# A change to a kernel

A Trainium2 kernel in raw Bass. Each change is traced through the code before it is run; then its result is given, and at the end why.

## The inputs

From the reference program:

~~~python
kernel_name = 'mk_perceiver_d1_seqx_r4_843d24'
~~~

The reference program's inputs, by name, type and shape:

~~~text
x: float32 [32, 64, 256]
ctx_768: float32 [32, 1601, 192]
L0_xattn_Wq: float32 [256, 1024]
L0_xattn_Wkv: float32 [192, 2048]
L0_xattn_Wproj: float32 [1024, 256]
L0_xattn_bproj: float32 [256]
L0_attn_W_in: float32 [1024, 256]
L0_attn_conv_w: float32 [512, 4]
L0_attn_conv_b: float32 [512]
L0_attn_W_xproj: float32 [33, 512]
L0_attn_A_log: float32 [16]
L0_attn_D_param: float32 [512]
L0_attn_W_out: float32 [256, 512]
L0_ffn_gW1: float32 [256, 256]
L0_ffn_gb1: float32 [256]
L0_ffn_gW2: float32 [8, 256]
L0_ffn_gb2: float32 [8]
L0_ffn_eW1: float32 [8, 1024, 256]
L0_ffn_eb1: float32 [8, 1024]
L0_ffn_eW2: float32 [8, 256, 1024]
L0_ffn_eb2: float32 [8, 256]
~~~

## The kernel

This version passes the check below. Parts that the changes do not touch are left out, as marked.

~~~python
from contextlib import ExitStack
import numpy as np
import concourse.bass as bass
from concourse import mybir
F32 = mybir.dt.float32
F16 = mybir.dt.float16
ALU = mybir.AluOpType
ACT = mybir.ActivationFunctionType
AX_X = mybir.AxisListType.X
P = 128
B, T, C = 32, 64, 256
J, CTX = 1601, 192
# ... lines 13 to 15 left out
NPAIR = B // 2
JT = J // P
JR = J - JT * P
JN = JT + 1
C1 = CTX - P
SCALE = DK ** -0.5
EPS = 1e-5
DI, DS, DC = 512, 16, 4
KD = DI // P
XD = 2 * DS + 1
E, DFF = 8, 1024
# ... lines 27 to 30 left out
class LayerNorm:
    def __init__(self, nc, ctx, tag, X, ident, psum, xT, nhalf, xn=None, room=None):
        def sb(name, shape):
            return ctx.enter_context(nc.sbuf_tensor(f"{tag}_{name}", shape, F32))
        def sem(name):
            return ctx.enter_context(nc.semaphore(f"{tag}_{name}"))
# ... lines 37 to 51 left out
    def statistics(self, dve):
# ... lines 53 to 59 left out
        dve.tensor_tensor(self.diff[:, :], st[:, :, 1], st[:, :, 4], ALU.subtract).then_inc(self.stats_done, 1)
# ... lines 61 to 74 left out
    def pair_factors(self, dve, cols, done):
        st = self.stats
        diff, var, mean, rstd = (v[:, cols] for v in (self.diff, self.var, self.mean, self.rstd))
        dve.wait_ge(self.stats_done, done)
        dve.tensor_tensor(diff, st[:, cols, 1], st[:, cols, 4], ALU.subtract).then_inc(self.stats_done, 1)
        dve.tensor_tensor(mean, st[:, cols, 1], st[:, cols, 4], ALU.add).then_inc(self.stats_done, 1)
        dve.tensor_tensor(var, st[:, cols, 2], st[:, cols, 5], ALU.add).then_inc(self.stats_done, 1)
        dve.wait_ge(self.stats_done, done + 1)
        dve.scalar_tensor_tensor(rstd, diff, 0.25, diff, ALU.mult, ALU.mult).then_inc(self.stats_done, 1)
        dve.wait_ge(self.stats_done, done + 4)
        dve.tensor_scalar(mean, mean, 0.5, None, ALU.mult).then_inc(self.stats_done, 1)
        dve.scalar_tensor_tensor(diff, var, 1.0 / C, rstd, ALU.mult, ALU.add).then_inc(self.stats_done, 1)
        dve.wait_ge(self.stats_done, done + 6)
# ... lines 88 to 91 left out
    def pair_rows(self, dve, pairs, n):
        dve.wait_ge(self.rstd_done, n)
        for p in pairs:
            if p >= self.slots:
                dve.wait_ge(self.turned, (p - self.slots) // 2 + 1)
            dve.tensor_scalar(self.xn[:, p % self.slots, :], self.X[:, p, :], self.mean[:, p:p + 1], self.rstd[:, p:p + 1],
                              ALU.subtract, ALU.mult).then_inc(self.normed, 1)
# ... lines 99 to 107 left out
    def keep(self, act, g):
        act.wait_ge(self.turned, g + 1)
        act.activation(self.xT[:, :, 2 * g * P:(2 * g + 2) * P].rearrange("p k (n t) -> p k n t", n=2),
                       bank(self.psum, 4 + g % 4).rearrange("p (n k t) -> p k n t", n=2, k=2),
                       ACT.Copy).then_inc(self.kept, 1)
class GateRoom:
    def __init__(self, Q0, sem):
# ... lines 115 to 124 left out
        self.hT = full[:, 0:2048]
        self.eb2r = full[:, 1024:1024 + C]
        self.hi_cut, self.lo_cut = sem("ff_hi_cut"), sem("ff_lo_cut")
        self.wnat_in = [sem(f"wnat_in{n}") for n in range(2)]
        self.whi_in, self.wlo_in = ([sem(f"w{half}_in{n}") for n in range(2)] for half in ("hi", "lo"))
        self.whi, self.wlo = ([full[:, 2048 + 1024 * n + 512 * m:2560 + 1024 * n + 512 * m].bitcast(F16)
                               .rearrange("p (u n) -> p u n", u=8) for n in range(2)] for m in range(2))
class StateSpaceWeights:
# ... lines 133 to 145 left out
    def load(self, nc, sp, a, n):
        if n == 0:
            sp.dma_start(self.Win, a["WinT"].rearrange("(k p) n -> p k n", p=P)).then_inc(self.loaded, 16)
        elif n == 1:
            sp.dma_start(self.Wx, a["Wx"].rearrange("(k p) n -> p k n", p=P)).then_inc(self.loaded, 16)
            sp.dma_start(self.spread, a["spread"]).then_inc(self.loaded, 16)
        elif n == 2:
# ... lines 153 to 160 left out
def build(nc, a, out):
    with ExitStack() as top:
        def sem(name):
            return top.enter_context(nc.semaphore(name))
        def tensor_in(ctx):
            def sb(name, shape, dt=F32):
                return ctx.enter_context(nc.sbuf_tensor(name, shape, dt))
            return sb
        sb = tensor_in(top)
        psum = top.enter_context(nc.psum_tensor("psum", [P, 8 * 512], F32))
        X = sb("X", [P, NPAIR, C])
        ident = sb("ident", [P, P])
        nhalf = sb("nhalf", [P, NPAIR])
        xT = sb("xT", [P, 2, B * T + 2 * PAIR_TOK])
        XS = nc.dram_tensor("x_rows", (B * T, C), F32, kind="Internal").ap()
        with ExitStack() as mid:
            Q0 = tensor_in(mid)("Q0", [P, 4, 2, H * T], F16)
            ss = StateSpaceWeights(Q0, sem)
            attention(nc, a, sem, tensor_in, psum, X, ident, nhalf, xT, Q0, ss)
            room = GateRoom(Q0, sem)
            state_space(nc, a, sem, tensor_in, psum, X, ident, nhalf, xT, XS, ss, room)
            experts(nc, a, out, sem, tensor_in, psum, X, ident, nhalf, xT, room)
def attention(nc, a, sem, tensor_in, psum, X, ident, nhalf, xT, Q0, ss):
    with ExitStack() as ctx:
        sb = tensor_in(ctx)
        Wq16 = sb("Wq16", [P, 2, 2, H * DK], F16)
        xh = sb("xh", [P, 2, 2, 2 * PAIR_TOK], F16)
        WkD = sb("WkD", [P, 2, HP, 2, 2 * P], F16)
        Wv16 = sb("Wv16", [P, 2, HP, 2, P], F16)
        Wp16 = sb("Wp16", [P, 2, HP, C], F16)
        qT = sb("qT", [P, HP, 2, PAIR_TOK], F16)
        Q = [Q0, sb("Q1", [P, 4, 2, H * T], F16)]
        yN = [sb(f"yN{i}", [P, JN, 2 * CTX], F16) for i in range(2)]
        yT = [sb(f"yT{i}", [P, 3, J + 1], F16) for i in range(2)]
        JH = 801
        PIECES, RING = 8, 3
        stage = [sb(f"stage{i}", [P, JH]) for i in range(RING)]
# ... lines 198 to 207 stand in the diff
        R = [sb(f"R{i}", [P, 2, 4, PAIR_TOK], F16) for i in range(2)]
        mx = sb("mx", [P, 4])
        nb = sb("nb", [P, 2])
        den = sb("den", [P, 4])
        rden = sb("rden", [P, 4])
        bpr = sb("bpr", [P, C])
        Wk32 = Q[1][:, :, :, :].rearrange("p s b n -> p (s b n)").bitcast(F32)
        WvS = Wk32[:, 0:HP * 3 * P].rearrange("p (g s n) -> p g s n", g=HP, s=3)
        Wpr = yN[1][:, :, :].rearrange("p n c -> p (n c)")[:, 0:2 * HP * C].bitcast(F32).rearrange("p (g c) -> p g c", g=HP)
        Wq32 = OT[:, :, :, :, :].rearrange("p g b s n -> p (g b s n)").bitcast(F32)[:, 0:2 * H * DK].rearrange("p (k n) -> p k n", k=2)
        xn = xT[:, :, B * T:]
        ln = LayerNorm(nc, ctx, "ln1", X, ident, psum, xT, nhalf, xn)
        shift = sb("shift", [P, NPAIR])
        shifted = sem("shifted")
        ln2 = LayerNorm(nc, ctx, "ln2", X, ident, psum, xT, nhalf, xn)
        XN2 = [v.bitcast(F32)[:, 0:9 * C].rearrange("p (n c) -> p n c", c=C)
               for v in (yN[0][:, :, :].rearrange("p n c -> p (n c)"), yT[0][:, :, :].rearrange("p s j -> p (s j)"))]
        x_in, x_rest, w_in, wk_in, bias_in = sem("x_in"), sem("x_rest"), sem("w_in"), [sem("wk_in0"), sem("wk_in1")], sem("bias_in")
        wq_hi, wq_lo, rows_hi, rows_kept = sem("wq_hi"), sem("wq_lo"), sem("rows_hi"), sem("rows_kept")
        half_set, wk_hi, wk_lo, x_biased = sem("half_set"), sem("wk_hi"), sem("wk_lo"), sem("x_biased")
        wpr_in, wvs_in = sem("wpr_in"), sem("wvs_in")
        wvp_done, wvp_hi, wvp_kept = sem("wvp_done"), sem("wvp_hi"), sem("wvp_kept")
        SB = 223
        psS = psum[:, SB:SB + J]
        CHUNKS = [(max(0, 512 * c - SB), min(J, 512 * (c + 1) - SB)) for c in range(4)]
        psP = bank(psum, 4, C)
        psT = bank(psum, 5)
        psO = bank(psum, 6)
        psM = bank(psum, 7)
        wk_flat = WkD[:, :, :, :, :].rearrange("p w g h n -> p w (g h n)")
        CUTS = HP // 2
        def fold_bank(n):
            return bank(psum, 4 + n % 3).rearrange("p (g c) -> p g c", c=C)
        def folded(w, n):
            g = 2 * (n % CUTS)
            return Wp16[:, w, g:g + 2, :] if n < CUTS else Wv16[:, w, g:g + 2, :, :].rearrange("p g s n -> p g (s n)")
        def steps(p):
            return (0, 1, 2, 3, 5, 6, 7, 8, 9, 10) if p else (4, 5, 6, 7, 8, 9, 10, 11, 13, 14)
        loaded = [sem(f"loaded{i}") for i in range(RING)]
        hi_cut = sem("hi_cut")
        piece_cut = sem("piece_cut")
        pad_set = sem("halves_padded")
        scored = sem("scored")
        maxed = sem("maxed")
        biased = sem("biased")
        expd = sem("expd")
# ... lines 254 to 259 stand in the diff
        olo_kept = sem("olo_kept")
        normed = sem("normed")
        o_hi = sem("o_hi")
        o_kept = sem("o_kept")
        o_turned = [sem(f"o_turned{i}") for i in range(2)]
        valued = sem("valued")
        r_hi = sem("r_hi")
        r_kept = sem("r_kept")
        q_done = sem("q_done")
        q_hi = sem("q_hi")
        q_kept = sem("q_kept")
        qk_done = sem("qk_done")
        qk_hi = sem("qk_hi")
        qk_lo = sem("qk_lo")
        projected = sem("projected")
        x_added = sem("x_added")
        NT = 16 * NPAIR
        BEHIND = 2
        def place(G):
            p, t = divmod(G, 16)
# ... lines 280 to 286 stand in the diff
            return slice(0, JH) if part % 2 == 0 else slice(JH, J)
        block = ctx.enter_context(nc.Block())
        @block.sync
        def _(sp):
            def load(K):
                be, part = divmod(K, PIECES)
                s, done = stage[K % RING], loaded[K % RING]
                yt, yn = a["ctxT"][be], a["ctxN"][be]
                if K >= RING:
                    sp.wait_ge(piece_cut, K - RING + 1)
                if part < 2:
                    cols = half_cols(part)
                    sp.dma_start(s[:, 0:cols.stop - cols.start], yt[0:P, cols]).then_inc(done, 16)
                elif part < 4:
                    cols = half_cols(part)
                    sp.dma_start(s[0:C1, 0:cols.stop - cols.start], yt[P:CTX, cols]).then_inc(done, 16)
                    sp.dma_start(s[C1:P, 0:cols.stop - cols.start], yt[P:CTX, cols]).then_inc(done, 16)
                elif part < 7:
                    m = 4 * (part - 4)
# ... lines 306 to 311 stand in the diff
            sp.dma_start(ident[:, :], a["ident"]).then_inc(x_in, 16)
            Wk4 = Wk32.rearrange("p (g h n) -> p g h n", g=HP, h=2)
            for g in (0, 4):
                if g:
                    load(0)
                for h2 in range(2):
                    for half in (slice(0, DK), slice(DK, P)):
                        sp.dma_start(Wk4[half, g:g + 4, h2, :], a["WkS"][h2 * DK:(h2 + 1) * DK, g:g + 4, h2, :]).then_inc(wk_in[g // 4], 16)
            for K in range(1, RING):
                load(K)
            sp.dma_start(bpr[:, :], a["bproj"].partition_broadcast(P)).then_inc(bias_in, 16)
            sp.dma_start(Wpr, a["Wproj"].rearrange("(g p) n -> p g n", p=P)).then_inc(wpr_in, 16)
            load(RING)
            sp.wait_ge(wk_lo, HP)
            sp.dma_start(WvS, a["WvS"]).then_inc(wvs_in, 16)
# ... lines 327 to 333 stand in the diff
                if p:
                    sp.wait_ge(valued, 2 * (p - 1) + tt // 4 + 1)
                sp.dma_start_transpose(OT[:, tt, b, :, :], Oh[G % 2][:, :]).then_inc(o_turned[G % 2], 16)
            for G in range(NT + BEHIND + 1):
                if G < NT:
# ... lines 339 to 349 stand in the diff
                elif G < NT - 4:
                    if G == B * PIECES - PIECES - 2:
                        sp.wait_ge(scored, 2 * 16 * (NPAIR - 1))
                    n = G - (B * PIECES - PIECES - 2)
                    if n < 4:
                        ss.load(nc, sp, a, n)
        @block.gpsimd
        def _(pool):
            def cut(K):
                be, part = divmod(K, PIECES)
                s, N_, T_ = stage[K % RING], yN[be % 2], yT[be % 2]
                if be == 1 and part == 4:
                    pool.wait_ge(wvp_done, CUTS)
                if be >= 2 and part == 0:
                    pool.wait_ge(scored, 2 * HP * (be - 1))
                if be >= 2 and part == 4:
                    pool.wait_ge(summed, HP * (be - 1))
                pool.wait_ge(loaded[K % RING], loaded_by(K))
                if part < 4:
                    cols = half_cols(part)
# ... lines 370 to 390 stand in the diff
                pool.tensor_tensor(norm.rstd[:, cols], norm.var[:, cols], nhalf[:, cols], ALU.pow).then_inc(norm.rstd_done, 1)
            factor(ln, 1, slice(0, 2))
            for K in range(PIECES):
                cut(K)
            cut(PIECES)
            for G in range(NT):
                p, t = divmod(G, 16)
                if t == 8:
                    if p == 0:
                        pool.wait_ge(bias_in, 16)
                    pool.wait_ge(ln.normed, 2 * (p // 2) + 2)
                    pool.tensor_tensor(X[:, p, :], X[:, p, :], bpr[:, :], ALU.add).then_inc(x_biased, 1)
                if G == 7:
                    factor(ln, 2, slice(2, NPAIR))
                if G == NT - 6:
                    factor(ln2, 1, slice(0, NPAIR - 1))
                pool.wait_ge(hi_kept, G + 1)
                if G >= 2:
                    pool.wait_ge(lo_turned[G % 2], 16 * (G // 2))
                pool.tensor_tensor(pl[G % 2][:, 0:J], prob[G % 2], ph[G % 2][:, 0:J], ALU.subtract).then_inc(lo_kept, 1)
                if G + PIECES + 1 < B * PIECES:
                    cut(G + PIECES + 1)
            factor(ln2, 2, slice(NPAIR - 1, NPAIR))
        @block.tensor
        def _(pe):
            def q_half(pair, half, ps=psM):
                for g in range(4):
                    for n, (w, x, k) in enumerate([(0, 0, 0), (0, 0, 1), (0, 1, 0), (0, 1, 1), (1, 0, 0), (1, 0, 1)]):
# ... lines 419 to 431 left out
            def score(G):
                p, t, b, tt = place(G)
                if tt == 0:
                    pe.wait_ge(piece_cut, PIECES * (G // HP) + 4)
                if t == 0:
                    pe.wait_ge(qk_lo, HP * (p + 1) if p else 4)
                if p == 0 and 4 <= t < HP:
                    pe.wait_ge(qk_lo, t + 1)
                if G:
                    pe.wait_ge(expd, G)
                for c in (0, 3, 1, 2):
                    lo, hi = CHUNKS[c]
                    rows = slice(0, C1) if c < 2 else slice(C1, P)
                    pe.matmul(psS[:, lo:hi], Q[p % 2][rows, 3, b, tt * P:(tt + 1) * P], yT[b][rows, 1, lo:hi],
                              start=True, stop=False)
                for c in range(4):
                    lo, hi = CHUNKS[c]
                    for n, (q, y) in enumerate([(0, 0), (1, 1), (0, 2), (2, 0)]):
                        ins = pe.matmul(psS[:, lo:hi], Q[p % 2][:, q, b, tt * P:(tt + 1) * P],
                                        yT[b][:, y, lo:hi], start=False, stop=(n == 3))
                    if c in (1, 3):
                        ins.then_inc(scored, 1)
            def gather(G):
                b = G // HP % 2
                if G % HP == 0:
                    pe.wait_ge(piece_cut, PIECES * (G // HP + 1))
                if G:
                    pe.wait_ge(normed, G)
                else:
# ... lines 461 to 471 stand in the diff
                    pe.wait_ge(o_turned[i], 8 * (16 * p + HP + 4 * half + 4))
                for j in range(4):
                    g = 4 * half + j
                    for i, (s, w, part) in enumerate([(0, 0, 0), (2, 0, 0), (0, 1, 0), (1, 0, 1), (1, 1, 1)]):
                        for h2 in range(2):
                            cols = slice(h2 * DK, h2 * DK + DK)
                            ins = pe.matmul(psM[cols, j * P:(j + 1) * P].rearrange("p (b t) -> p b t", b=2),
                                            Wv16[:, w, g, part, cols], OT[:, g, :, s, cols], start=(i == 0), stop=(i == 4))
                ins.then_inc(valued, 1)
            def project(n):
                p, half = divmod(n, 2)
                pe.wait_ge(r_kept, n + 1)
                if half == 0 and p:
                    pe.wait_ge(x_added, p)
                for j in range(4):
                    for m, (o, w) in enumerate([(0, 0), (0, 1), (1, 0)]):
                        ins = pe.matmul(psP, R[half][:, o, j, :], Wp16[:, w, 4 * half + j, :],
                                        start=(half == j == m == 0), stop=(half == 1 and j == 3 and m == 2))
                ins.then_inc(projected, 1)
            def turn_rows(g):
                pe.wait_ge(ln.normed, 2 * g + 2)
                for n in range(2):
                    for k in range(2):
                        ins = pe.transpose(psM[:, (2 * n + k) * P:(2 * n + k + 1) * P], xn[:, n, k * P:(k + 1) * P], ident[:, :])
                ins.then_inc(ln.turned, 1)
            def turn_next(g):
                pe.wait_ge(ln2.normed, 2 * g + 2)
                if g == 0:
                    pe.wait_ge(expd, NT)
# ... lines 501 to 539 left out
            for G in range(NT + BEHIND + 5):
                p, t = divmod(G, 16)
                if G < NT:
                    score(G)
                if BEHIND <= G < NT + BEHIND:
                    gather(G - BEHIND)
                for g in {NT + 1: range(4), NT + 3: range(4, 7), NT + 6: range(7, 8)}.get(G, ()):
# ... lines 547 to 567 left out
                if t == 15 and G < NT:
# ... lines 569 to 575 left out
                if t in steps(p) and p + 1 < NPAIR:
# ... lines 577 to 582 left out
                    elif i < 3:
# ... lines 584 to 591 left out
                        q_half(p + 1, i)
                    else:
                        qk_group(i - 2)
        @block.scalar
        def _(act):
            def q_copy(n, ps=psM):
                half = n % 2
                act.wait_ge(q_done, n + 1)
                for h2 in range(2):
                    rows = slice(DK * h2, DK * h2 + DK)
                    ins = act.activation(qT[rows, 4 * half:4 * half + 4, h2, :], ps[rows, :].rearrange("p (g t) -> p g t", g=4),
                                         ACT.Copy)
                ins.then_inc(q_hi, 1)
            def qk_high(n, ps=psM):
                p, g = divmod(n, HP)
                act.wait_ge(qk_done, n + 1)
                for c in range(2):
                    ins = act.activation(Q[p % 2][:, c, :, 2 * g * T:(2 * g + 2) * T].rearrange("p b (h t) -> p h b t", h=2),
                                         ps[:, 2 * c * P:(2 * c + 2) * P].rearrange("p (h b t) -> p h b t", h=2, b=2),
                                         ACT.Copy)
                ins.then_inc(qk_hi, 1)
            def exponentials(G):
                act.wait_ge(biased, G + 1)
                if G >= 2:
                    act.wait_ge(lo_kept, G - 1)
                act.activation(prob[G % 2], psS, ACT.Exp, bias=nb[:, G % 2:G % 2 + 1], scale=SCALE,
                               accum_out=den[:, G % 4:G % 4 + 1]).then_inc(expd, 1)
            def sum_low(G):
# ... lines 620 to 625 stand in the diff
                    act.wait_ge(o_turned[G % 2], 16 * (G // 2))
                act.activation(Oh[G % 2][:, 0:CTX], psT[:, 0:CTX], ACT.Copy).then_inc(o_hi, 1)
            def r_high(n):
                act.wait_ge(valued, n + 1)
                if n >= 2:
                    act.wait_ge(projected, n - 1)
                act.activation(R[n % 2][:, 0, :, :], psM.rearrange("p (g t) -> p g t", g=4), ACT.Copy).then_inc(r_hi, 1)
            def keep_next(g):
                act.wait_ge(ln2.turned, g + 1)
                act.activation(xT[:, :, 2 * g * P:(2 * g + 2) * P].rearrange("p k (n t) -> p k n t", n=2),
                               bank(psum, g % 4).rearrange("p (n k t) -> p k n t", n=2, k=2), ACT.Copy).then_inc(ln2.kept, 1)
            def normal_rows(g):
                act.wait_ge(shifted, 1)
                act.wait_ge(ln.turned, g)
                for n in range(2):
                    pair = 2 * g + n
                    act.activation(xn[:, n, :], X[:, pair, :], ACT.Identity, bias=shift[:, pair:pair + 1],
                                   scale=ln.rstd[:, pair:pair + 1]).then_inc(ln.normed, 1)
            def keep_rows(g):
                act.wait_ge(ln.turned, g + 1)
                act.activation(xh[:, 0, :, :].rearrange("p k (n t) -> p k n t", n=2),
                               psM.rearrange("p (n k t) -> p k n t", n=2, k=2), ACT.Copy).then_inc(rows_hi, 1)
# ... lines 648 to 653 stand in the diff
                act.activation(Wq16[:, 0, :, w], Wq32[:, :, w], ACT.Copy).then_inc(wq_hi, 1)
            def wk_high(half):
                w = slice(2048 * half, 2048 * half + 2048)
                act.wait_ge(wk_in[half], 64)
                act.activation(wk_flat[:, 0, w], Wk32[:, w], ACT.Copy).then_inc(wk_hi, 1)
            wk_high(0)
            keep_rows(0)
            for half in range(2):
                q_copy(half, bank(psum, half))
            for g in range(4):
                qk_high(g, bank(psum, (2 + g) % 4))
            wk_high(1)
            for G in range(NT + BEHIND + 5):
                p, t = divmod(G, 16)
                if G < NT:
                    exponentials(G)
                if BEHIND + 1 <= G < NT + BEHIND + 1:
                    o_high(G - BEHIND - 1)
                for g in {NT + 2: range(4), NT + 3: range(4, 7), NT + 6: range(7, 8)}.get(G, ()):
# ... lines 673 to 678 stand in the diff
                if G < 4:
                    qk_high(G + 4)
                if t == 4 and p:
                    r_high(2 * p - 1)
                if t == 11 and p % 2 == 0 and p + 2 < NPAIR:
                    normal_rows(p // 2 + 1)
                if t == 12 and p % 2 == 0 and p + 2 < NPAIR:
                    keep_rows(p // 2 + 1)
                if t == 15 and G < NT:
                    r_high(2 * p)
                if t in steps(p) and p + 1 < NPAIR:
                    i = steps(p).index(t)
                    if i < 2:
                        q_copy(2 * p + 2 + i)
                    else:
                        qk_high(HP * (p + 1) + i - 2)
        @block.vector
        def _(dve):
            def q_low(n, ps=psM):
                half = n % 2
                dve.wait_ge(q_hi, n + 1)
                for h2 in range(2):
                    rows, other = slice(DK * h2, DK * h2 + DK), slice(DK - DK * h2, P - DK * h2)
                    ins = dve.tensor_tensor(qT[other, 4 * half:4 * half + 4, h2, :], ps[rows, :].rearrange("p (g t) -> p g t", g=4),
                                            qT[rows, 4 * half:4 * half + 4, h2, :], ALU.subtract)
                ins.then_inc(q_kept, 1)
            def qk_low(n, ps=psM):
                p, g = divmod(n, HP)
                dve.wait_ge(qk_hi, n + 1)
                for c in range(2):
                    hi, lo = (Q[p % 2][:, s, :, 2 * g * T:(2 * g + 2) * T].rearrange("p b (h t) -> p h b t", h=2)
                              for s in (c, 2 + c))
                    ins = dve.tensor_tensor(lo, ps[:, 2 * c * P:(2 * c + 2) * P].rearrange("p (h b t) -> p h b t", h=2, b=2),
                                            hi, ALU.subtract)
                ins.then_inc(qk_lo, 1)
            def maximum(G):
                m = 2 * (G % 2)
                for n, (lo, hi) in enumerate([(0, JH), (JH, J)]):
                    dve.wait_ge(scored, 2 * G + n + 1)
                    dve.tensor_reduce(mx[:, m + n:m + n + 1], psS[:, lo:hi], AX_X, ALU.max).then_inc(maxed, 1)
# ... lines 719 to 721 left out
            def high(G):
                dve.wait_ge(expd, G + 1)
                if G >= 2:
                    dve.wait_ge(hi_turned[G % 2], 16 * (G // 2))
                dve.tensor_copy(ph[G % 2][:, 0:J], prob[G % 2]).then_inc(hi_kept, 1)
# ... lines 727 to 729 left out
            def normalise(G):
# ... lines 731 to 733 left out
                dve.scalar_tensor_tensor(psT[:, 0:CTX], psO[:, 0:CTX], rden[:, G % 4:G % 4 + 1], Olo[:, :], ALU.mult,
                                         ALU.add).then_inc(normed, 1)
            def o_low(G):
                o = Oh[G % 2]
                dve.wait_ge(o_hi, G + 1)
                dve.tensor_tensor(o[:, CTX:2 * P], psT[:, P:CTX], o[:, P:CTX], ALU.subtract)
                dve.tensor_tensor(o[:, 2 * P:], psT[:, 0:P], o[:, 0:P], ALU.subtract).then_inc(o_kept, 1)
            def r_low(n):
                dve.wait_ge(r_hi, n + 1)
                dve.tensor_tensor(R[n % 2][:, 1, :, :], psM.rearrange("p (g t) -> p g t", g=4), R[n % 2][:, 0, :, :],
                                  ALU.subtract).then_inc(r_kept, 1)
# ... lines 745 to 747 left out
            def factors(norm, cols, done):
                st = norm.stats
                diff, var, mean, rstd = (v[:, cols] for v in (norm.diff, norm.var, norm.mean, norm.rstd))
                dve.wait_ge(norm.stats_done, done)
                dve.tensor_tensor(diff, st[:, cols, 1], st[:, cols, 4], ALU.subtract).then_inc(norm.stats_done, 1)
                dve.tensor_tensor(mean, st[:, cols, 1], st[:, cols, 4], ALU.add).then_inc(norm.stats_done, 1)
                dve.tensor_tensor(var, st[:, cols, 2], st[:, cols, 5], ALU.add).then_inc(norm.stats_done, 1)
                dve.wait_ge(norm.stats_done, done + 1)
                dve.scalar_tensor_tensor(rstd, diff, 0.25, diff, ALU.mult, ALU.mult).then_inc(norm.stats_done, 1)
                dve.wait_ge(norm.stats_done, done + 4)
                dve.tensor_scalar(mean, mean, 0.5, None, ALU.mult).then_inc(norm.stats_done, 1)
                dve.scalar_tensor_tensor(diff, var, 1.0 / C, rstd, ALU.mult, ALU.add).then_inc(norm.stats_done, 1)
                dve.wait_ge(norm.stats_done, done + 6)
                dve.tensor_scalar(var, diff, EPS, None, ALU.add).then_inc(norm.var_done, 1)
            def next_rows(pairs):
                for pair in pairs:
                    dve.tensor_scalar(XN2[pair // 9][:, pair % 9, :], X[:, pair, :], ln2.mean[:, pair:pair + 1],
                                      ln2.rstd[:, pair:pair + 1], ALU.subtract, ALU.mult).then_inc(ln2.normed, 1)
            def row_stats(pairs):
                for pair in pairs:
                    dve.bn_stats(ln.stats[:, pair, :], X[:, pair, :]).then_inc(ln.stats_done, 1)
            def rows_low(g):
                dve.wait_ge(rows_hi, g + 1)
                hi, lo = (xh[:, h, :, :].rearrange("p k (n t) -> p k n t", n=2) for h in range(2))
                dve.tensor_tensor(lo, psM.rearrange("p (n k t) -> p k n t", n=2, k=2), hi, ALU.subtract).then_inc(rows_kept, 1)
            def wq_low(half):
                w = slice(512 * half, 512 * half + 512)
                dve.wait_ge(wq_hi, half + 1)
                dve.tensor_tensor(Wq16[:, 1, :, w], Wq32[:, :, w], Wq16[:, 0, :, w], ALU.subtract).then_inc(wq_lo, 1)
            def row_shifts():
                dve.wait_ge(ln.rstd_done, 2)
                cols = slice(2, NPAIR)
                dve.scalar_tensor_tensor(shift[:, cols], ln.mean[:, cols], -1.0, ln.rstd[:, cols], ALU.mult,
                                         ALU.mult).then_inc(shifted, 1)
            def first_rows():
                dve.wait_ge(ln.rstd_done, 1)
                for n in range(2):
                    pair = n
                    dve.tensor_scalar(xn[:, n, :], X[:, pair, :], ln.mean[:, pair:pair + 1], ln.rstd[:, pair:pair + 1],
                                      ALU.subtract, ALU.mult).then_inc(ln.normed, 1)
            def wk_low(g):
                w = slice(512 * g, 512 * g + 512)
                dve.wait_ge(wk_hi, g // 4 + 1)
                dve.tensor_tensor(wk_flat[:, 1, w], Wk32[:, w], wk_flat[:, 0, w], ALU.subtract).then_inc(wk_lo, 1)
            def fold_low(n):
# ... lines 793 to 800 stand in the diff
            wq_low(0)
            first_rows()
            wq_low(1)
            for g in range(4):
                wk_low(g)
                if g == 0:
                    rows_low(0)
            q_low(0, bank(psum, 0))
            q_low(1, bank(psum, 1))
            for g in range(4):
                qk_low(g, bank(psum, (2 + g) % 4))
            for g in range(4, HP):
                wk_low(g)
            for G in range(NT + BEHIND + 5):
                p, t = divmod(G, 16)
                if G < NT:
                    maximum(G)
                    if G == 6:
                        factors(ln, slice(2, NPAIR), NPAIR + 6)
                    if G == 8:
                        row_shifts()
                    if G == NT - 8:
                        factors(ln2, slice(0, NPAIR - 1), NPAIR - 1)
                    high(G)
                    reciprocal(G)
                if BEHIND + 1 <= G < NT + BEHIND + 1:
                    o_low(G - BEHIND - 1)
                if G == NT + 1:
                    dve.wait_ge(ln2.rstd_done, 1)
                    dve.wait_ge(lo_kept, NT)
                    dve.wait_ge(scored, 2 * NT)
                    dve.wait_ge(summed, NT - 1)
                    next_rows(range(8))
                if G == NT + 3:
                    next_rows(range(8, NPAIR - 1))
                if BEHIND <= G < NT + BEHIND:
# ... lines 837 to 846 left out
                if t == 15 and G < NT:
# ... lines 848 to 864 left out
                if G == NT + 6:
# ... lines 866 to 869 left out
def state_space(nc, a, sem, tensor_in, psum, X, ident, nhalf, xT, XS, ss, room):
# ... lines 871 to 873 left out
    GB = P // DS
# ... lines 875 to 879 left out
    with ExitStack() as ctx:
        sb = tensor_in(ctx)
        xD = sb("xD", [P, KD, B * T])
        zs = sb("zs", [P, KD, B * T])
        Xtm = sb("Xtm", [P, NG * TB, DI], F16)
        ABC = sb("ABC", [P, 3, NG, T])
        sel = sb("sel", [P, 8, P], F16)
# ... lines 887 to 896 left out
        with ExitStack() as cs:
            sbs = tensor_in(cs)
            Win, Wx, spread, cw, cb, ident16 = ss.Win, ss.Wx, ss.spread, ss.cw, ss.cb, ss.ident16
            xd = sbs("xd", [XR, 2, NG, GB, T], F16)
            spread16 = sbs("spread16", [XR, 3, WIN], F16)
# ... lines 902 to 904 left out
            x16 = sbs("x16", [P, KD, TB, 2, 8 * GB], F16)
# ... lines 906 to 923 left out
            pad_set = sem("pad_set")
            block = cs.enter_context(nc.Block())
            @block.sync
            def _(sp):
                sp.dma_start(XS.rearrange("(n p) c -> p n c", p=P), X[:, :, :]).then_inc(x_stored, 16)
                by_batch = a["sel"].rearrange("(h t b) s m -> h b t s m", h=2, b=GB)
                for h in range(2):
                    for b in range(GB):
                        lo = 64 * h + 8 * b
                        sp.dma_start(sel[lo:lo + 8, :, :], by_batch[h, b]).then_inc(sel_in, 16)
# ... lines 934 to 937 left out
            def low(engine, g, tiles):
                engine.wait_ge(x_hi, g + 1)
                for k in tiles:
                    v = x16[:, k, :, :, :].rearrange("p c h (b t) -> p h b c t", b=GB)
                    ins = engine.tensor_tensor(v[:, 1], xs[g % 2][:, k, :].rearrange("p (b c t) -> p b c t", b=GB, c=TB),
                                               v[:, 0], ALU.subtract)
                ins.then_inc(x_lo, 1)
            @block.tensor
            def _(pe):
# ... lines 947 to 961 left out
                def turn(g, q):
                    half = bank(psum, 1 + q % 3).bitcast(F16)
# ... lines 964 to 979 left out
                def spread_dbl(part):
                    gs = PARTS[part]
                    for q in range(3):
                        for b in range(GB):
                            lo = (GB - 1 - b) * DS
                            for h in range(2):
                                ins = pe.matmul(psum[:, 2048 + q * NG * T + gs.start * T:2048 + q * NG * T + gs.stop * T],
                                                spread16[:, q, lo:lo + P], xd[:, h, gs, b, :],
# ... lines 988 to 1011 left out
            def _(act):
                act.wait_ge(ss_in, 128)
                act.wait_ge(pad_set, 1)
                def copy_x(g):
# ... lines 1016 to 1018 left out
                    act.activation(xpad[:, :, :, DC - 1:],
                                   psum[:, 0:2048].rearrange("p (k b t) -> p k b t", k=KD, b=GB),
                                   ACT.Copy).then_inc(x_copied, 1)
                def copy_abc(part):
                    gs = PARTS[part]
                    act.wait_ge(abc_done, part + 1)
                    act.activation(ABC[:, :, gs, :], psum[:, 2048:2048 + 3 * NG * T].rearrange("p (q g t) -> p q g t", q=3, g=NG)[:, :, gs, :],
                                   ACT.Copy).then_inc(abc_kept, 1)
                def dt_exponential(part):
                    cols = slice(PARTS[part].start * T, PARTS[part].stop * T)
                    act.wait_ge(dt_step, 16 * part + 1)
                    act.activation(w[1][:, cols], w[0][:, cols], ACT.Exp).then_inc(dt_exp, 1)
                def decays(part):
                    gs = PARTS[part]
                    act.wait_ge(dt_step, 16 * part + 16)
# ... lines 1034 to 1036 left out
                act.activation(spread16[:, :, :], spread[:, :, :], ACT.Copy).then_inc(spread_set, 1)
                for g in range(NG + 1):
# ... lines 1039 to 1046 left out
                    if g:
                        for q in range(4):
                            if q == 3:
                                act.wait_ge(xd_done, g)
                                act.activation(xd[:, 0, g - 1, :, :].rearrange("p b t -> p (b t)"), psum[0:XR, 0:GT],
                                               ACT.Copy).then_inc(xd_hi, 1)
                            act.wait_ge(x_turned, 4 * (g - 1) + q + 1)
                            act.activation(Xtm[:, (g - 1) * TB + 2 * q:(g - 1) * TB + 2 * q + 2, :].rearrange("p a c -> p (a c)"),
                                           bank(psum, 1 + q % 3).bitcast(F16), ACT.Copy).then_inc(xtm_kept, 1)
# ... lines 1056 to 1063 left out
                    if g < NG:
                        act.wait_ge(xs_done, g + 1)
                        for k in range(KD):
                            ins = act.activation(x16[:, k, :, 0, :].rearrange("p c (b t) -> p b c t", b=GB),
                                                 xs[g % 2][:, k, :].rearrange("p (b c t) -> p b c t", b=GB, c=TB), ACT.Copy)
                        ins.then_inc(x_hi, 1)
                        for k in range(KD):
                            act.activation(xD[:, k, g * GT:(g + 1) * GT], xs[g % 2][:, k, :], ACT.Copy, scale=Dp[:, k:k + 1])
# ... lines 1072 to 1076 left out
            def _(pool):
                pool.memset(xpad[:, :, :, 0:DC - 1], 0.0).then_inc(pad_set, 1)
# ... lines 1079 to 1081 left out
            def _(dve):
# ... lines 1083 to 1088 left out
                def small_low(g):
                    dve.wait_ge(xd_hi, g + 1)
                    hi, lo = (xd[:, h, g, :, :].rearrange("p b t -> p (b t)") for h in range(2))
                    dve.tensor_tensor(lo, psum[0:XR, 0:GT], hi, ALU.subtract).then_inc(xd_kept, 1)
                def step_sizes(part, between=None):
                    gs = PARTS[part]
                    v = [x[:, gs.start * T:gs.stop * T] for x in w]
                    dve.wait_ge(abc_kept, part + 1)
                    step(dve.tensor_scalar(v[0], ABC[:, 2, gs, :].rearrange("p g t -> p (g t)"), 0.0, None, ALU.min))
                    dve.wait_ge(dt_exp, 2 * part + 1)
# ... lines 1099 to 1122 left out
                    if part == 0:
# ... lines 1124 to 1129 left out
                    assert n[0] == 16 * part + 16
# ... lines 1131 to 1163 left out
        wcut = [[h2[2 * n + m][:, :].bitcast(F16) for m in range(2)] for n in range(2)]
# ... lines 1165 to 1272 left out
        def _(act):
            def copy_sums(f):
# ... lines 1275 to 1277 left out
                act.activation(ysb[f % 2][:, :], psY[f % 2], ACT.Copy).then_inc(ysb_kept, 1)
            for t in range(T):
                for g in range(NG):
                    act.wait_ge(clipped, NG * t + g + 1)
                    act.activation(h1[g][:, :], hs[g][(t + 1) % 2][:, :], ACT.Copy,
# ... lines 1283 to 1418 left out
def cut_weights(pool, room, wnat, cut, st):
    nat = wnat.rearrange("p e (v q h a) -> p v h q e a", v=4, q=4, h=2)
    hi, lo = (c.rearrange("p (v h q e a) -> p v h q e a", v=4, h=2, q=4, e=E) for c in cut)
    for v in range(4):
        for h in range(2):
            pool.tensor_copy(hi[:, v, h], nat[:, v, h]).then_inc(room.hi_cut, 1)
    pool.wait_ge(room.hi_cut, 8 * st + 8)
    for v in range(4):
        for h in range(2):
            pool.tensor_tensor(lo[:, v, h], nat[:, v, h], hi[:, v, h], ALU.subtract).then_inc(room.lo_cut, 1)
def turn_weights(sp, room, cut, st):
    sp.wait_ge(room.hi_cut, 8 * st + 8)
# ... lines 1431 to 1433 left out
def experts(nc, a, out, sem, tensor_in, psum, X, ident, nhalf, xT, room):
    NQ = T // 4
    with ExitStack() as ctx:
        sb = tensor_in(ctx)
# ... lines 1438 to 1440 left out
        wcut = [[sb(f"w{half}{n}", [P, 8 * P], F16)[:, :] for half in ("hi", "lo")] for n in range(2)]
        whi, wlo = room.whi, room.wlo
        hT = room.hT
        Gbd = [sb(f"Gbd{n}", [P, T, 4], F16) for n in range(2)]
        Gexp = sb("Gexp", [P, T, B], F16)
        eb1s = sb("eb1s", [P, DFF], F16)
        eb2s = sb("eb2s", [P, C], F16)
        first = sb("first", [P, 4])
        ghi = sb("ghi", [P, T], F16)
        glo = sb("glo", [P, T], F16)
# ... lines 1451 to 1489 left out
        def mixed_in(n, pair):
            lo = 1024 * mix_banks(n, pair)
            return psum[:, lo:lo + 1024].rearrange("p (g t a) -> p t g a", g=4, a=4)
# ... lines 1493 to 1519 left out
        def _(pe):
# ... lines 1521 to 1544 left out
            def apply1(ob, q):
# ... lines 1546 to 1554 left out
                elif r == 0 and ob:
# ... lines 1556 to 1572 left out
            def apply2(ob, q):
# ... lines 1574 to 1589 left out
                for j in range(4):
                    t = 4 * q + j
                    ins = pe.matmul(ps[32 * j:32 * j + 32, :], hT[:, t * B:(t + 1) * B], W2[:, t, :],
# ... lines 1593 to 1595 left out
            def keep_clock(n):
                for _ in range(2 * n):
                    pe.matmul(apply_bank(2)[:, 0:256], ident[:, :].bitcast(F16)[:, 0:P], Gbd[0][:, :, :].rearrange("p t a -> p (t a)"),
# ... lines 1599 to 1604 left out
            for half in range(2 * FT + 1):
                ob, second = divmod(half, 2)
                for k in range(8):
# ... lines 1608 to 1617 left out
                    elif ob:
# ... lines 1619 to 1624 left out
        def _(act):
            def keep_mixed(st, v):
                n = 4 * st + v
                act.wait_ge(mixed[0], n + 1)
                act.activation(mixed_out(st, 2 * v), mixed_in(n, 0), ACT.Copy).then_inc(kept[0], 1)
            def keep_pre(ob, G):
# ... lines 1631 to 1633 left out
                act.activation(hpre[G % 2], apply_bank(G), ACT.Copy).then_inc(hpre_kept, 1)
            def keep_turned(ob, G):
                act.wait_ge(h_turned, 4 * ob + G + 1)
                act.activation(hT[:, 512 * G:512 * G + 512], apply_bank(G), ACT.Relu).then_inc(h_kept, 1)
            for half in range(2 * FT + 1):
                ob, second = divmod(half, 2)
                for k in range(8):
# ... lines 1641 to 1648 left out
                    elif ob and k == 0:
# ... lines 1650 to 1652 left out
        def _(dve):
# ... lines 1654 to 1663 left out
            def bias_rows(n):
# ... lines 1665 to 1669 left out
                else:
                    dve.wait_ge(eb_done, n)
                    dve.tensor_tensor(s[64:96, :], r[64:96, :], s[64:96, :], ALU.subtract).then_inc(eb_done, 1)
# ... lines 1673 to 1682 left out
            dve.tensor_tensor(glo[:, :], g32[:, :], ghi[:, :], ALU.subtract).then_inc(g_step, 1)
# ... lines 1684 to 1700 left out
def kernel(**inputs):
# ... lines 1702 to 1706 left out
    wk, wv = (w.T.reshape(HP, 2, DK, CTX) for w in (Wkv[:, :HD], Wkv[:, HD:]))
    WkS = np.zeros((2, DK, HP, 2, 2 * P), np.float32)
    WvS = np.zeros((2, DK, HP, 3, P), np.float32)
    for h2 in range(2):
        k, v = wk[:, h2].transpose(1, 0, 2), wv[:, h2].transpose(1, 0, 2)
        WkS[h2, :, :, h2, :CTX] = k
        WkS[h2, :, :, h2, CTX:] = k[:, :, P:]
# ... lines 1714 to 1725 left out
    arrays = {
# ... lines 1727 to 1729 left out
        "ctxN": ctx[:, :JT * P].reshape(B, JT, P, CTX).transpose(0, 2, 1, 3),
        "ctxR": ctx[:, JT * P:],
# ... lines 1732 to 1749 left out
~~~

## The check

Each version is built for the chip and then run in the instruction-level simulator with its race detector on. The run must end, and the outputs must be finite and agree with the reference within bounds. A version can fail by a data race, a semaphore race, a deadlock, NaN or inf, wrong values, a read of memory that it has not written, or a refusal by the build. The simulator fills memory that was never written with NaN and refuses most reads of bytes that still belong to an earlier tile. The race detector takes semaphore waits and drains, with what follows from them, as order. Queue order serves between TensorE's matmuls and transposes, except in the row-tile case below; on another engine it does not order a compute instruction's write after an earlier compute instruction's read, whatever the distance. It also counts as data races, when nothing orders them, two engines on one PSUM bank and 32-partition quadrant, reads included; two matmuls from different row tiles of one tiling mode into one bank and quadrant; and two Pool instructions in which different Q7 cores both read or both write the same 16 partitions, the cores being counted from each operand's start partition. A wait on an engine's compute instruction covers its earlier compute instructions. Most reads of SBUF or PSUM bytes last written under another tensor's name are refused, padding included.

## Change 1, to the kernel above

~~~diff
--- before.py
+++ after.py
@@ -198,10 +198,11 @@
         xT_flat = xT[:, :, :].rearrange("p k t -> p (k t)")
         halves = xT_flat[:, B * T + 2 * PAIR_TOK:].bitcast(F16)
         prob = [xT_flat[:, 0:J], sb("prob", [P, J])[:, :]]
-        ph = [halves[:, 0:JN * P], sb("ph", [P, JN * P], F16)[:, :]]
-        pl = [halves[:, JN * P:2 * JN * P], sb("pl", [P, JN * P], F16)[:, :]]
-        hT = [sb(f"hT{i}", [P, JN, P], F16) for i in range(2)]
-        lT = [sb(f"lT{i}", [P, JN, P], F16) for i in range(2)]
+        TAIL, KEY = JT * P, JN * P
+        ph = [halves[:, 0:KEY], sb("ph", [P, KEY], F16)[:, :]]
+        pl = [halves[:, KEY:2 * KEY + P], sb("pl", [P, KEY + P], F16)[:, :]]
+        hT = [sb(f"hT{i}", [P, JT, P], F16) for i in range(2)]
+        lT = [sb(f"lT{i}", [P, JN + 1, P], F16) for i in range(2)]
         Olo = sb("Olo", [P, CTX])
         Oh = [sb(f"Oh{i}", [P, 3 * P], F16) for i in range(2)]
         OT = sb("OT", [P, HP, 2, 3, P], F16)
@@ -254,6 +255,8 @@
         recip = sem("recip")
         hi_kept = sem("hi_kept")
         lo_kept = sem("lo_kept")
+        tail_kept = sem("tail_kept")
+        rows_clear = sem("tail_rows_clear")
         hi_turned = [sem(f"hi_turned{i}") for i in range(2)]
         lo_turned = [sem(f"lo_turned{i}") for i in range(2)]
         summed = sem("summed")
@@ -280,7 +283,9 @@
             b, tt = divmod(t, HP)
             return p, t, b, tt
         def transfers(part):
-            return 2 if part in (2, 3) else 1
+            return {2: 2, 3: 2, 7: 3}.get(part, 1)
+        def high_cuts(K):
+            return K + 1 + (K + 1) // PIECES
         def loaded_by(K):
             return 16 * sum(transfers(k % PIECES) for k in range(K % RING, K + 1, RING))
         def half_cols(part):
@@ -306,6 +311,8 @@
                     sp.dma_start(s[:, 0:4 * CTX].rearrange("p (m c) -> p m c", c=CTX), yn[:, m:m + 4, :]).then_inc(done, 16)
                 else:
                     sp.dma_start(s[0:JR, 0:CTX], a["ctxR"][be]).then_inc(done, 16)
+                    sp.dma_start(s[JR:P, 0:CTX], a["ctxR"][be][0:P - JR, :]).then_inc(done, 16)
+                    sp.dma_start(s[96:98, CTX:2 * CTX], a["ctxR"][be][JR - 2:JR, :]).then_inc(done, 16)
             rows = a["x"].rearrange("(n p) c -> p n c", p=P)
             sp.dma_start(X[:, 0:2, :], rows[:, 0:2, :]).then_inc(x_in, 16)
             sp.dma_start(Wq32, a["Wq"].rearrange("(k p) n -> p k n", p=P)).then_inc(w_in, 16)
@@ -327,7 +334,7 @@
             sp.dma_start(X[:, 2:, :], rows[:, 2:, :]).then_inc(x_rest, 16)
             for K in range(RING + 1, PIECES + 2):
                 load(K)
-            sp.wait_ge(pad_set, 4)
+            sp.wait_ge(pad_set, 2)
             def turn_o(G):
                 p, t, b, tt = place(G)
                 sp.wait_ge(o_kept, G + 1)
@@ -339,11 +346,12 @@
                     if G >= 2:
                         sp.wait_ge(summed, G - 1)
                     sp.wait_ge(hi_kept, G + 1)
-                    sp.dma_start_transpose(hT[G % 2][:, :, :], ph[G % 2]).then_inc(hi_turned[G % 2], 16)
+                    sp.dma_start_transpose(hT[G % 2][:, :, :], ph[G % 2][:, 0:TAIL]).then_inc(hi_turned[G % 2], 16)
                 if G > BEHIND:
                     turn_o(G - BEHIND - 1)
                 if G < NT:
                     sp.wait_ge(lo_kept, G + 1)
+                    sp.wait_ge(tail_kept, G + 1)
                     sp.dma_start_transpose(lT[G % 2][:, :, :], pl[G % 2]).then_inc(lo_turned[G % 2], 16)
                 if G + PIECES + 2 < B * PIECES:
                     load(G + PIECES + 2)
@@ -370,21 +378,29 @@
                     v = s[:, 0:cols.stop - cols.start]
                     if part < 2:
                         pool.tensor_copy(T_[:, 0, cols], v).then_inc(hi_cut, 1)
-                        pool.wait_ge(hi_cut, K + 1)
+                        pool.wait_ge(hi_cut, high_cuts(K))
                         pool.tensor_tensor(T_[:, 2, cols], v, T_[:, 0, cols], ALU.subtract).then_inc(piece_cut, 1)
                     else:
                         pool.tensor_copy(T_[:, 1, cols], v).then_inc(hi_cut, 1)
-                        pool.wait_ge(hi_cut, K + 1)
+                        pool.wait_ge(hi_cut, high_cuts(K))
                         low = slice(C1, P) if part == 2 else slice(0, C1)
                         pool.tensor_tensor(T_[low, 1, cols], v[low, :], T_[low, 1, cols], ALU.subtract).then_inc(piece_cut, 1)
                         if part == 2:
                             pool.wait_ge(piece_cut, K + 1)
+                elif part < 7:
+                    m = 4 * (part - 4)
+                    v = s[:, 0:4 * CTX].rearrange("p (m c) -> p m c", c=CTX)
+                    pool.tensor_copy(N_[:, m:m + 4, 0:CTX], v).then_inc(hi_cut, 1)
+                    pool.wait_ge(hi_cut, high_cuts(K))
+                    pool.tensor_tensor(N_[:, m:m + 4, CTX:], v, N_[:, m:m + 4, 0:CTX], ALU.subtract).then_inc(piece_cut, 1)
                 else:
-                    m, w, r = 4 * (part - 4), (4, 4, 4, 1)[part - 4], JR if part == 7 else P
-                    v = s[0:r, 0:w * CTX].rearrange("p (m c) -> p m c", c=CTX)
-                    pool.tensor_copy(N_[0:r, m:m + w, 0:CTX], v).then_inc(hi_cut, 1)
-                    pool.wait_ge(hi_cut, K + 1)
-                    pool.tensor_tensor(N_[0:r, m:m + w, CTX:], v, N_[0:r, m:m + w, 0:CTX], ALU.subtract).then_inc(piece_cut, 1)
+                    if be < 2:
+                        pool.wait_ge(rows_clear, be + 1)
+                    pool.tensor_copy(N_[:, JT, 0:CTX], s[:, 0:CTX]).then_inc(hi_cut, 1)
+                    pool.wait_ge(hi_cut, high_cuts(K) - 1)
+                    pool.tensor_copy(N_[96:98, JT, CTX:], s[96:98, CTX:2 * CTX]).then_inc(hi_cut, 1)
+                    pool.wait_ge(hi_cut, high_cuts(K))
+                    pool.tensor_tensor(N_[0:JR, JT, CTX:], s[0:JR, 0:CTX], N_[0:JR, JT, 0:CTX], ALU.subtract).then_inc(piece_cut, 1)
             pool.wait_ge(half_set, 1)
             def factor(norm, n, cols):
                 pool.wait_ge(norm.var_done, n)
@@ -461,11 +477,11 @@
                     pe.wait_ge(wvp_kept, 2 * CUTS)
                 pe.wait_ge(hi_turned[G % 2], 16 * (G // 2 + 1))
                 pe.wait_ge(lo_turned[G % 2], 16 * (G // 2 + 1))
-                for n in range(JN):
-                    k = P if n < JT else JR
-                    pe.matmul(psO[:, 0:2 * CTX], hT[G % 2][0:k, n, :], yN[b][0:k, n, :], start=(n == 0), stop=False)
-                    ins = pe.matmul(psO[:, 0:CTX], lT[G % 2][0:k, n, :], yN[b][0:k, n, 0:CTX], start=False, stop=(n == JN - 1))
-                ins.then_inc(summed, 1)
+                for n in range(JT):
+                    pe.matmul(psO[:, 0:2 * CTX], hT[G % 2][:, n, :], yN[b][:, n, :], start=(n == 0), stop=False)
+                    pe.matmul(psO[:, 0:CTX], lT[G % 2][:, n, :], yN[b][:, n, 0:CTX], start=False, stop=False)
+                pe.matmul(psO[:, 0:CTX], lT[G % 2][:, JT, :], yN[b][:, JT, 0:CTX], start=False, stop=False)
+                pe.matmul(psO[:, 0:CTX], lT[G % 2][0:98, JN, :], yN[b][0:98, JT, CTX:], start=False, stop=True).then_inc(summed, 1)
             def values(n):
                 p, half = divmod(n, 2)
                 for i in range(2):
@@ -620,6 +636,14 @@
                 act.wait_ge(summed, G + 1)
                 act.wait_ge(recip, G + 1)
                 act.activation(Olo[:, :], psO[:, CTX:2 * CTX], ACT.Copy, scale=rden[:, G % 4:G % 4 + 1]).then_inc(olo_kept, 1)
+            def tail_high(G):
+                act.wait_ge(hi_kept, G + 1)
+                if G >= 2:
+                    act.wait_ge(lo_turned[G % 2], 16 * (G // 2))
+                lo, hi = pl[G % 2], ph[G % 2]
+                act.activation(lo[:, J:KEY], hi[:, TAIL:TAIL + KEY - J], ACT.Copy)
+                act.activation(lo[:, KEY:KEY + JR], hi[:, TAIL:J], ACT.Copy)
+                act.activation(lo[:, KEY + 96:KEY + 98], hi[:, J - 2:J], ACT.Copy).then_inc(tail_kept, 1)
             def o_high(G):
                 act.wait_ge(normed, G + 1)
                 if G >= 2:
@@ -648,6 +672,7 @@
             def fold_high(n):
                 act.wait_ge(wvp_done, n + 1)
                 act.activation(folded(0, n), fold_bank(n), ACT.Copy).then_inc(wvp_hi, 1)
+            act.wait_ge(pad_set, 2)
             act.wait_ge(w_in, 16)
             for half in range(2):
                 w = slice(512 * half, 512 * half + 512)
@@ -673,6 +698,8 @@
                     keep_next(g)
                 if BEHIND <= G < NT + BEHIND:
                     sum_low(G - BEHIND)
+                if G < NT:
+                    tail_high(G)
                 if G < 2:
                     for n in range(CUTS * G, CUTS * G + CUTS):
                         fold_high(n)
@@ -793,8 +820,10 @@
                 dve.wait_ge(wvp_hi, n + 1)
                 dve.tensor_tensor(folded(1, n), fold_bank(n), folded(0, n), ALU.subtract).then_inc(wvp_kept, 1)
             dve.memset(nhalf[:, :], -0.5).then_inc(half_set, 1)
-            for v in ph + pl:
-                dve.memset(v[:, J:], 0.0).then_inc(pad_set, 1)
+            for v in pl:
+                dve.memset(v[:, KEY + JR:], 0.0).then_inc(pad_set, 1)
+            for v in yN:
+                dve.memset(v[64:96, JT, CTX:], 0.0).then_inc(rows_clear, 1)
             dve.wait_ge(x_in, 32)
             row_stats(range(2))
             factors(ln, slice(0, 2), 2)
~~~

### Trace

Step 1. The hunks in order.
- Buffers: `TAIL`=12·128=1536 and `KEY`=13·128=1664. `pl` grows to 1792 columns, `hT` shrinks to 12 tiles, `lT` grows to 14.
- Semaphores `tail_kept` and `rows_clear` are new.
- `transfers(7)` becomes 3, and `high_cuts(K)` replaces K+1.
- The part 7 load gains two DMAs, into `s[65:128, 0:192]` and `s[96:98, 192:384]`.
- `pad_set` is waited at 2. The high transpose takes `ph[:, 0:1536]`, and the low transpose also waits for `tail_kept`.
- Pool's part 7 cut now has two copies and one subtract.
- `gather` runs 12 tile pairs plus two closing matmuls.
- ACT gains `tail_high` and a first wait on `pad_set`.
- DVE now memsets `pl[:, 1729:]` and `yN[64:96, 12, 192:]`.

Step 2. Is the tail arithmetic the same sum? JR=1601−1536=65, and KEY−J=63. Tile 12 of `lT` is `pl[:, 1536:1664]`: columns 0..64 hold the low tail, and 65..127 hold `hi[:, 1536:1599]`. Tile 12 of `yN` high holds ctxR rows 0..64, then rows 0..62 in partitions 65..127. That gives lo·Yhi for 65 keys and hi·Yhi for keys 0..62. Tile 13 has `hi[:, 1536:1601]` in rows 0..64 against Ylo, zeros in rows 65..95, and `hi[:, 1599:1601]` in rows 96, 97 against `s[96:98, CTX:2*CTX]`, which is ctxR rows 63, 64. Keys 63 and 64 are thereby supplied. Hi·Ylo now lands in columns 0:CTX instead of CTX:2·CTX, and `normalise` adds both halves with the same `rden`. The sum is complete.

Step 3. Is every byte that the closing matmuls read written? `lT[:, 12]` comes from `pl` 1536..1663, with J.. filled by ACT. Tile 13 takes 1664..1728 from ACT, and 1729..1791 from the memset `v[:, KEY + JR:]`, with 1760, 1761 overwritten by ACT. The matmul reads `yN[0:98, 12, CTX:]`: rows 0..64 from the subtract, 64..95 from the memset (row 64 overwritten), 96..97 from Pool's copy. Rows 98..127 are not read. `ph` beyond J is now unwritten, but the transpose stops at 1536 and `tail_high` at J. No NaN source remains there.

Step 4. Memset order against later writers. For `pl`, ACT's first instruction is `act.wait_ge(pad_set, 2)`, and SP waits likewise; both increments are DVE's. For `yN`, `pool.wait_ge(rows_clear, be + 1)` is met at K=7 by one memset and at K=15 by two. `Wpr` occupies `yN[1]` elements 0..4095, while the memset starts at 12·384+192=4800, so the Wproj DMA is untouched.

Step 5. Do the counts on `hi_cut` agree? K=0: 1. K=7: high_cuts=8+1=9; the first copy makes 8 and `high_cuts(K) - 1`=8 waits for exactly it, the second makes 9. K=8: 9+1=10, matching 9+1. K=15: 18, matching 16+2. K=255: 256+32=288, the total. `loaded_by` adds 48 for part 7, matching three DMAs of 16. Reloading a stage waits for `piece_cut` of its former piece, so later increments cannot fill an earlier wait.

Step 6. Pool cores: the copy at partitions 96:98 starts its own core count at 96, so core 0 writes where core 6 wrote in the copy before. The wait at `high_cuts(K) - 1` stands between them and also covers older Pool instructions. The next full-width instruction comes behind `pool.wait_ge(hi_cut, high_cuts(K))`. Such a completion wait between cores is present on both sides.

Step 7. Can ACT's read of `ph` meet DVE's rewrite? `tail_high(G)` waits for `hi_kept` ≥ G+1. DVE's `high(G+2)` writes the same slot after `dve.wait_ge(expd, G + 3)`, whose increment is ACT's `exponentials(G+2)`, issued two iterations after `tail_high(G)`. A wait covers the engine's earlier instructions, so the read is ordered. For G=0: `high(2)` waits for `expd` 3, behind `tail_high(0)`.

Step 8. Can ACT's write of `pl` meet the transpose of two tiles before? For G=2, `lo_turned[0]` ≥ 16; for G=255, `lo_turned[1]` ≥ 2032, the 127 earlier odd transposes. That orders it. Pool writes 0..1600 and ACT 1601 upward, disjoint bytes. The last activation carries `tail_kept` and covers the two before it; SP waits for G+1 before reading all 1792 columns.

Step 9. Does the new edge close a cycle? In iteration G, ACT runs `exponentials(G)`, `o_high(G-3)`, `sum_low(G-2)`, `tail_high(G)`. `sum_low(G-2)` needs gather G−2, hence `lo_turned` of G−2, hence `tail_kept` G−1, given in ACT iteration G−2. `tail_high(G)` needs DVE `high(G)`, which needs `expd` from ACT just before, plus the transpose of G−2. SP's `turn_o(G-3)` needs `o_kept` G−2, from DVE's `o_low(G-3)`, which waits for `o_hi` from ACT's `o_high(G-3)`, and that stands before `tail_high(G)`. At G=0 and 1 `fold_high` comes after `tail_high`, and DVE `high` precedes any fold work in its iteration as far as is printed. `rows_clear` and `pad_set` come at DVE's head. No cycle is found.

Step 10. Reuse of `yN` tile 12 for be ≥ 2: part 4 waits for `summed` ≥ 8·(be−1), at be=2 gathers 0..7, and part 7 follows on Pool. PE reads after `piece_cut` ≥ 8·(be+1), whose last increment is the part 7 subtract behind both copies.

Step 11. Aliases in `xT`. Taking PAIR_TOK as 128, `halves` begins at float 2304 and `pl[0]` ends at half 3456, short of `xn`'s second plane at half 4096. At the end `next_rows` waits for `summed` NT−1, so gather 254 has consumed the last `pl[0]` transpose and, through `tail_kept`, ACT's last read of `ph[0]`, before `keep_next` overwrites them.

Step 12. Operand rules and space. Both transposes have 2-byte data, 128 partitions and multiples of 128 columns; `pl[0]` begins 12544 bytes into `xT`, a multiple of 32. The K=98 matmul starts at partition 0 on both operands. Space: `pl` +256 bytes, `hT` −512, `lT` +512, net +256. With H=16, DK=64, HP=8, the printed tensors come to about 228184 bytes (attention plus X, ident, nhalf, `xT`, Q0, and LayerNorms taken as 640 each). Against 229376 that leaves about 1.1 KiB before padding. This exceeds the skill's roughly 208 KiB net of DMA scratch, but the passing version already did by all but 256 bytes, so the scratch is evidently not deducted here. Two semaphores are added; their total depends on left-out lines.

Step 13. PSUM flags: the first matmul starts the bank and the last has stop on columns 0:CTX, with `summed` on it, all on PE in order. The wide half gets its last write at n=11, covered by the same increment.

Step 14. Nothing found fails. The riskiest new access is ACT's read of `ph` in `tail_high`, closed by DVE's `dve.wait_ge(expd, G + 1)`. Residual doubt lies in the near-full SBUF and the unseen semaphore total. The forecast is a pass.

Verdict before the run: it passes the check (chance of passing: 87 in 100).

### Result

The version passed the check.

## Why change 1 passed

A near version failed with a data race:

~~~text
RaceCondition: Serialization hazard (Pool instruction with Q7 core 4 writing SBUF partitions 64-79 then Pool instruction with Q7 core 0 writing SBUF partitions 64-79): the earlier instruction is Pool instruction #20 and engine Pool is only synchronized with Pool instructions through #19 when the current instruction issues; two Q7 cores both reading, or both writing, the same 16 SBUF partitions at the same time can corrupt data and hang the Pool engine (seen on trn2 hardware). Make the Pool engine wait for the earlier instruction's completion before it issues the current one.
Earlier instruction:
[cut]
~~~

From that version to this one:

~~~diff
--- before.py
+++ after.py
@@ -396,7 +396,7 @@
                 else:
                     if be < 2:
-                        pool.memset(N_[64:96, JT, CTX:], 0.0).then_inc(rows_clear, 1)
                         pool.wait_ge(rows_clear, be + 1)
                     pool.tensor_copy(N_[:, JT, 0:CTX], s[:, 0:CTX]).then_inc(hi_cut, 1)
+                    pool.wait_ge(hi_cut, high_cuts(K) - 1)
                     pool.tensor_copy(N_[96:98, JT, CTX:], s[96:98, CTX:2 * CTX]).then_inc(hi_cut, 1)
                     pool.wait_ge(hi_cut, high_cuts(K))
@@ -823,4 +823,6 @@
             for v in pl:
                 dve.memset(v[:, KEY + JR:], 0.0).then_inc(pad_set, 1)
+            for v in yN:
+                dve.memset(v[64:96, JT, CTX:], 0.0).then_inc(rows_clear, 1)
             dve.wait_ge(x_in, 32)
             row_stats(range(2))
~~~

The closest risk is Pool's core map in the part 7 cut. Q7 cores are counted from the operand's start partition. A full-width copy has core 6 on partitions 96 to 111, and `N_[96:98, JT, CTX:]` puts core 0 there. `pool.wait_ge(hi_cut, high_cuts(K) - 1)` makes the first copy finish before the second issues, and `pool.wait_ge(hi_cut, high_cuts(K))` does the same before the subtract.

The near version broke the same rule earlier in the same cut, just before the first copy. Its `pool.memset(N_[64:96, JT, CTX:], 0.0)` starts at 64, so its core 0 writes 64-79. An instruction that starts at 0 writes 64-79 with core 4. The printed part of the message does not name the pair. It is likely part 6's subtract followed by this memset: that piece's `hi_cut` wait covers its copy (likely #19), not the subtract (likely #20), and only afterwards did `rows_clear` wait.

Here the memset is on DVE, outside the Pool rule, and Pool still takes `pool.wait_ge(rows_clear, be + 1)` before writing those rows. The missing wait between the two copies was a further fault by the same rule; that pair is not run alone.

The passing kernel's `low = slice(C1, P)` subtract also starts at 64; the `hi_cut` wait before it and `pool.wait_ge(piece_cut, K + 1)` after it protect it.

The rule is stated by the message.

On a chip. No chip run of this version is shown, and a pass in the simulator leaves that open.

The trace in hindsight. The forecast was right. Step 6 decided it with the two `hi_cut` waits, and step 4 closed the DVE memset through `rows_clear`; step 14 named another access as riskiest.

Step 12 is false: the tensors do not come to "about 228184 bytes". With its own assumptions (H=16, LayerNorms at 640 each) they come to 211808, which is about 1,000 bytes below about 212,800 (about 208 KiB). So "This exceeds the skill's roughly 208 KiB" is false, and the inference that scratch is not deducted has no support.

Step 11's PAIR_TOK, step 12's H and LayerNorm sizes and step 9's fold order rested on left-out lines. The pass settles that the build had space and semaphores enough, and that the simulated run ended.

To carry over. When a Pool instruction on a partition subrange is put between Pool instructions that start elsewhere, count the Q7 cores from each operand's start partition and check that a completion wait covers the last instruction before it, not just an earlier one.
